# Two-layer graph attention network followed by a mixture-of-experts feed-forward block

A Trainium2 kernel in raw Bass, and a series of changes to it. Each change is traced through the code, then its result is given.

The kernel projects nodes, aggregates messages over edges sorted into 128-node tiles, does so again for a second layer, and then runs the experts; the check's inputs give NG = 20 groups of eight tiles and D = 256. In `phase_aggregate` GpSimd gathers source rows into `gat`, SP loads `own` and, in layer 2, `res`, VectorE builds the selection matrices, scores and weights, ScalarE takes the exponentials, and TensorE does the transposes, the score sums in `small` and the weighted sums in `sump`. `groups` gives VectorE, ScalarE and TensorE one schedule: in `body(g)`, step u runs `tile` for group g, `weigh` for group g + 1 and `select` for group g + 2. The SBUF buffers `sources`, `gat`, `own`, `sel`, `ex`, `w` and `res` rotate over three slots. Counting semaphores such as `sums_ready`, `agg_ready`, `ad_ready` and `w_ready` order the engines, and the `Chain` objects order dependent VectorE instructions.

## The inputs

The reference program's inputs, by name, type and shape:

~~~text
x: float32 [20000, 256]
src: int32 [10000]
dst: int32 [10000]
L0_gnn_W1: float32 [256, 256]
L0_gnn_att_src1: float32 [4, 64]
L0_gnn_att_dst1: float32 [4, 64]
L0_gnn_b1: float32 [256]
L0_gnn_W2: float32 [256, 256]
L0_gnn_att_src2: float32 [1, 256]
L0_gnn_att_dst2: float32 [1, 256]
L0_gnn_b2: float32 [256]
L0_ffn_Wr: float32 [256, 8]
L0_ffn_br: float32 [8]
L0_ffn_W1: float32 [8, 256, 256]
L0_ffn_b1: float32 [8, 256]
L0_ffn_g1: float32 [8, 256]
L0_ffn_be1: float32 [8, 256]
L0_ffn_m1: float32 [8, 256]
L0_ffn_v1: float32 [8, 256]
L0_ffn_W2: float32 [8, 256, 256]
L0_ffn_b2: float32 [8, 256]
L0_ffn_g2: float32 [8, 256]
L0_ffn_be2: float32 [8, 256]
L0_ffn_m2: float32 [8, 256]
L0_ffn_v2: float32 [8, 256]
L0_ffn_Wo: float32 [8, 256, 256]
L0_ffn_bo: float32 [8, 256]
~~~

## The kernel

This version passes the check below. Parts that the changes do not touch are left out, as marked.

~~~python
import numpy as np
import concourse.bass as bass
from concourse import mybir
from contextlib import ExitStack
F32 = mybir.dt.float32
F32R = mybir.dt.float32r
BF16 = mybir.dt.bfloat16
I32 = mybir.dt.int32
ALU = mybir.AluOpType
ACT = mybir.ActivationFunctionType
AX = mybir.AxisListType
P = 128
LN_EPS = 1e-5
BN_EPS = 1e-3
SLOPE = 0.2
BIG = 3e38
NOWHERE = 1 << 20
TILE = 128
GROUP = 8
SUPER = 4
def ring(eng, count, front, back, slots=2):
    front(0, 0, 0)
    for i in range(slots):
        front(i + 1, (i + 1) % slots, (i + 1) // slots)
        back(i, i, 0)
    turns = (count - 1) // slots
    if turns > 1:
        with eng.Fori(1, turns) as k:
            for q in range(slots):
                front(slots * k + q + 1, (q + 1) % slots, k + (q + 1) // slots)
                back(slots * k + q, q, k)
    for i in range(slots * turns, count):
        if i + 1 < count:
            front(i + 1, (i + 1) % slots, (i + 1) // slots)
        back(i, i % slots, i // slots)
def wait_count(eng, sem, count):
    if isinstance(count, int) and count <= 0:
        return
    eng.wait_ge(sem, count)
def hold(eng, sem, count, passed):
    eng.wait_ge(sem, count)
    eng.sem_inc(passed, 1)
# ... lines 43 to 51 left out
    def __init__(self, eng, sem, per_round):
        self.eng, self.sem, self.per_round, self.n, self.base = eng, sem, per_round, 0, 0
    def round(self, i):
        self.base, self.n = i * self.per_round, 0
    def link(self, ins):
        self.n += 1
        ins.then_inc(self.sem, 1)
        self.eng.wait_ge(self.sem, self.base + self.n)
    def close(self):
        assert self.n == self.per_round, (self.n, self.per_round)
def gnn_ffn(nc, x, src, dst, W1, as1, ad1, b1, W2, as2, ad2, b2, Wr, br,
            fW1, fb1, g1, be1, m1, v1, fW2, fb2, g2, be2, m2, v2, Wo, bo, out):
    N, D = x.shape
    E = src.shape[0]
    HEADS, CH = as1.shape
    HID = HEADS * CH
    NE, _, FH = fW1.shape
    KD = D // P
    KH = FH // P
    SROWS = P * SUPER
    NSUPER = -(-N // SROWS)
    TAIL = N - (NSUPER - 1) * SROWS
    NT = NSUPER * SROWS // TILE
    NG = NT // GROUP
    NPAD = NT * TILE
    EROWS = 125
    ECOLS = E // EROWS
# ... lines 79 to 82 left out
    def dram(name, shape, dt=F32):
        return nc.dram_tensor(name, shape, dt, kind="Internal").ap()
# ... lines 85 to 90 left out
    def sem(name, ctx=top):
        return ctx.enter_context(nc.semaphore(name))
    def sb(ctx, name, shape, dt=F32):
        return ctx.enter_context(nc.sbuf_tensor(name, shape, dt))
    def ps(ctx, name, shape, dt=F32):
        return ctx.enter_context(nc.psum_tensor(name, shape, dt))
# ... lines 97 to 125 left out
def row_view(table, i, rows=P * SUPER, per=SUPER):
    return table[bass.ds(i * P * SUPER, rows), :].rearrange("(p j) d -> p j d", j=per)
def phase_edges_and_layer1(v):
    nc, sem, sb, ps = v["nc"], v["sem"], v["sb"], v["ps"]
    N, D, E, HEADS, CH, HID, NE, FH = (v[n] for n in ("N", "D", "E", "HEADS", "CH", "HID", "NE", "FH"))
    KD, KH, NSUPER, TAIL, NT, EROWS, ECOLS, NPAD = (v[n] for n in ("KD", "KH", "NSUPER", "TAIL", "NT", "EROWS", "ECOLS", "NPAD"))
# ... lines 132 to 137 left out
    HCOLS = W1COLS
    with ExitStack() as ctx:
        S = lambda name: sem("a_" + name, ctx)
# ... lines 141 to 159 left out
        KHID = HID // P
# ... lines 161 to 189 left out
        def _(sp):
            sp.wait_ge(const_ready, 1)
            sp.dma_start(ends[:, 0, :], v["src"].rearrange("(p c) -> p c", c=ECOLS)).then_inc(ends_loaded, 16)
            sp.dma_start(ends[:, 1, :], v["dst"].rearrange("(p c) -> p c", c=ECOLS)).then_inc(ends_loaded, 16)
            body = (EROWS - 1) * ECOLS
            sp.dma_start(ends[0:EROWS - 1, 2, :], v["dst"][1:1 + body].rearrange("(p c) -> p c", c=ECOLS)).then_inc(ends_loaded, 16)
            sp.dma_start(ends[EROWS - 1:EROWS, 2, 0:ECOLS - 1],
                         v["dst"][1 + body:E].rearrange("(p c) -> p c", p=1)).then_inc(ends_loaded, 16)
            sp.dma_start(edge_list[E:E + TILE, :].rearrange("(o e) t -> o e t", o=1), pad[:]).then_inc(list_stored, 16)
            def load(i, b, k):
                wait_count(sp, z_ready, i - 3)
                if isinstance(i, int) and i == last:
                    src = row_view(x, i, TAIL)
                    sp.dma_start(xin[b][0:TAIL // SUPER], src).then_inc(x_loaded[b], 16)
                else:
                    sp.dma_start(xin[b][:], row_view(x, i)).then_inc(x_loaded[b], 16)
            def fill_windows(i, b, k):
                if isinstance(i, int) and i == 0:
                    sp.wait_ge(pairs_ready, 1)
                    sp.dma_start(edge_list[0:E, :].rearrange("(p c) t -> p c t", c=ECOLS), pairs[:]).then_inc(list_stored, 16)
                    sp.wait_ge(list_stored, 32)
                    sp.wait_ge(starts_ready, 1)
                for j in range(NT // NSUPER):
                    t = i * (NT // NSUPER) + j
                    first = sp.value_load(starts_i[0:1, bass.ds(t, 1)], min_val=0, max_val=E)
                    sp.dma_start(windows[:, bass.ds(t, 1), :],
                                 edge_list[bass.ds(first, TILE), :].unsqueeze(1)).then_inc(window_loaded, 16)
            ring(sp, NSUPER, load, fill_windows, 4)
            sp.wait_ge(window_loaded, 16 * NT)
            for b in range(4):
                sp.wait_ge(h_stored[b], 16 * (NSUPER // 4))
# ... lines 221 to 256 left out
            def power(i, b, k):
                pool.wait_ge(var_ready, i + 1)
                nc.gpsimd.tensor_tensor(rstd[b % 2][:], vare[b % 2][:], eps_half[:, 0:SUPER], ALU.pow).then_inc(rstd_ready, 1)
# ... lines 260 to 265 left out
        def _(act):
# ... lines 267 to 295 left out
            def evac_h(i, b, k):
                if not (isinstance(i, int) and i < 2):
                    act.wait_ge(h_stored[(b - 2) % 4], 16 * (k if b < 2 else k + 1))
                for j in range(SUPER):
                    act.wait_ge(h_ready, i * SUPER + j + 1)
                    nc.scalar.activation(hrow[b % 2][:, j, :], hp[j % 2][:, 0:HCOLS], ACT.Copy).then_inc(hrow_ready, 1)
            ring(act, NSUPER, evac_zT, evac_h, 4)
        @block.vector
        def _(dve):
# ... lines 305 to 337 left out
            def moments(i, b, k):
# ... lines 339 to 347 left out
                chain.close()
                nc.vector.tensor_scalar(vare[b % 2][:], mv[b % 2][:, :, 1], LN_EPS, None, ALU.add).then_inc(var_ready, 1)
            def normalise(i, b, k):
                dve.wait_ge(rstd_ready, i + 1)
# ... lines 352 to 358 left out
        def _(pe):
# ... lines 360 to 364 left out
            nc.tensor.matmul(cnt_p[:, NT:NT + 1], ones_bf[0:EROWS, :], falls_any[:], start=True, stop=True,
                             skip_group_check=True).then_inc(counted, 1)
            pe.wait_ge(params_loaded, 16 * (KD + KHID + 2 * HEADS + 2 * (D // P) + 4))
            pe.wait_ge(const_ready, 1)
# ... lines 369 to 387 left out
            def transpose_z(i, b, k):
                pe.wait_ge(z_ready, i + 1)
                wait_count(pe, zT_ready, i - 1)
                for j in range(SUPER):
                    for c in range(KD):
                        ins = nc.tensor.transpose(zTp[b % 2][:, c, j * P:(j + 1) * P], z[b % 2][:, j, c * P:(c + 1) * P], ident[:])
                ins.then_inc(zTp_ready, 1)
            def project(i, b, k):
                pe.wait_ge(zT_ready, i + 1)
                for j in range(SUPER):
                    wait_count(pe, hrow_ready, i * SUPER + j - 1)
                    for c in range(KD):
                        ins = nc.tensor.matmul(hp[j % 2][:, 0:HCOLS], zT[b % 2][:, c, j * P:(j + 1) * P], W1x[:, c, :],
                                               start=(c == 0), stop=(c == KD - 1))
                    ins.then_inc(h_ready, 1)
            ring(pe, NSUPER, transpose_z, project, 4)
def phase_edge_by_edge(v, layer):
    nc, sem, sb = v["nc"], v["sem"], v["sb"]
    E, NT = v["E"], v["NT"]
    H = v["HEADS"] if layer == 1 else 1
    F = v["HID"] if layer == 1 else v["D"]
    COLS = v["W1COLS"] if layer == 1 else v["W2COLS"]
    C = F // H
    table = v["h1_table"] if layer == 1 else v["h2_table"]
    state, edge_list, bad_i = v["softmax_state"], v["edge_list"], v["bad_i"]
    saved = v["saved_rows"]
    with ExitStack() as ctx:
        S = lambda name: sem(f"s{layer}_" + name, ctx)
        T = lambda name, shape, dt=F32: sb(ctx, f"s{layer}_" + name, shape, dt)
# ... lines 417 to 427 left out
        w = T("w", [1, 2, H])
        add = T("add", [1, F])
        edges_loaded, parts_loaded, first_ready, state_stored = (
            S(n) for n in ("edges_loaded", "parts_loaded", "first_ready", "state_stored"))
# ... lines 432 to 435 left out
        def _(sp):
            with sp.If(sp.value_load(bad_i[0:1, 0:1], min_val=0, max_val=1) > 0):
                sp.dma_start(edges[:], edge_list[0:E, :].unsqueeze(0)).then_inc(edges_loaded, 16)
                with sp.Fori(0, NT) as t:
                    sp.dma_start(parts[:], table[bass.ds(t * P, P), F:F + 2 * H].rearrange("p (s h) -> p s h", s=2)).then_inc(parts_loaded, 16)
                    sp.dma_start(saved[bass.ds(t * P, P), 0:COLS], table[bass.ds(t * P, P), :]).then_inc(state_stored, 16)
                    sp.wait_ge(first_ready, t + 1)
                    sp.dma_start(state[bass.ds(t * P, P), 0:2 * H].rearrange("p (s h) -> p s h", s=2), first[:]).then_inc(state_stored, 16)
                    sp.wait_ge(state_stored, 32 * t + 32)
                    sp.sem_inc(passed, 1)
                sp.wait_ge(edges_loaded, 16)
                with sp.Fori(0, E) as e:
                    s = sp.value_load(edges[0:1, bass.ds(e, 1), 0], min_val=0, max_val=v["N"] - 1)
                    d = sp.value_load(edges[0:1, bass.ds(e, 1), 1], min_val=0, max_val=v["N"] - 1)
                    sp.dma_start(src_row[:], saved[bass.ds(s, 1), 0:COLS]).then_inc(rows_loaded, 16)
                    sp.dma_start(row[:], table[bass.ds(d, 1), :]).then_inc(rows_loaded, 16)
                    sp.dma_start(st[:], state[bass.ds(d, 1), 0:2 * H].rearrange("p (s h) -> p s h", s=2)).then_inc(rows_loaded, 16)
                    sp.wait_ge(row_ready, e + 1)
                    sp.dma_start(table[bass.ds(d, 1), :], row[:]).then_inc(rows_stored, 16)
                    sp.dma_start(state[bass.ds(d, 1), 0:2 * H].rearrange("p (s h) -> p s h", s=2), st[:]).then_inc(rows_stored, 16)
                    sp.wait_ge(rows_stored, 32 * e + 32)
                    sp.sem_inc(passed, 1)
        @block.scalar
        def _(act):
            with act.If(act.value_load(bad_i[0:1, 0:1], min_val=0, max_val=1) > 0):
                with act.Fori(0, E) as e:
                    act.wait_ge(df_ready, e + 1)
                    nc.scalar.activation(ex[:], df[:], ACT.Exp).then_inc(ex_ready, 1)
        @block.vector
        def _(dve):
            with dve.If(dve.value_load(bad_i[0:1, 0:1], min_val=0, max_val=1) > 0):
                init = Chain(dve, dve_chain, 1)
                with dve.Fori(0, NT) as t:
                    init.round(t)
                    dve.wait_ge(parts_loaded, 16 * t + 16)
                    init.link(nc.vector.tensor_tensor(first[:, 0], parts[:, 0], parts[:, 1], ALU.add))
                    nc.vector.scalar_tensor_tensor(out=first[:, 0], in0=first[:, 0], scalar=SLOPE, in1=first[:, 0],
                                                   op0=ALU.mult, op1=ALU.max)
                    nc.vector.memset(first[:, 1], 1.0).then_inc(first_ready, 1)
                chain = Chain(dve, dve_edge, 9)
                with dve.Fori(0, E) as e:
                    chain.round(e)
                    heads = lambda t: t[:, 0:F].rearrange("p (h c) -> p h c", h=H)
                    wide = lambda t: t.unsqueeze(2).broadcast_to([1, H, C])
                    dve.wait_ge(rows_loaded, 48 * e + 48)
                    chain.link(nc.vector.tensor_tensor(score[:], src_row[:, F:F + H], row[:, F + H:F + 2 * H], ALU.add))
                    chain.link(nc.vector.scalar_tensor_tensor(out=score[:], in0=score[:], scalar=SLOPE, in1=score[:],
                                                              op0=ALU.mult, op1=ALU.max))
                    chain.link(nc.vector.tensor_tensor(top[:], st[:, 0], score[:], ALU.max))
                    nc.vector.tensor_tensor(df[:, 0], st[:, 0], top[:], ALU.subtract)
                    nc.vector.tensor_tensor(df[:, 1], score[:], top[:], ALU.subtract).then_inc(df_ready, 1)
                    dve.wait_ge(ex_ready, e + 1)
                    chain.link(nc.vector.tensor_tensor(w[:, 0], st[:, 1], ex[:, 0], ALU.mult))
                    chain.link(nc.vector.tensor_tensor(st[:, 1], w[:, 0], ex[:, 1], ALU.add))
                    chain.link(nc.vector.tensor_scalar(st[:, 0], top[:], 1.0, None, ALU.mult))
                    chain.link(nc.vector.reciprocal(inv[:], st[:, 1]))
                    nc.vector.tensor_tensor(w[:, 0], w[:, 0], inv[:], ALU.mult)
                    chain.link(nc.vector.tensor_tensor(w[:, 1], ex[:, 1], inv[:], ALU.mult))
                    nc.vector.tensor_tensor(heads(add), heads(src_row), wide(w[:, 1]), ALU.mult)
                    chain.link(nc.vector.tensor_tensor(heads(row), heads(row), wide(w[:, 0]), ALU.mult))
                    nc.vector.tensor_tensor(row[:, 0:F], row[:, 0:F], add[:], ALU.add).then_inc(row_ready, 1)
                    chain.close()
def phase_aggregate(v, layer):
    nc, sem, sb, ps = v["nc"], v["sem"], v["sb"], v["ps"]
    N, D, NG = (v[n] for n in ("N", "D", "NG"))
    H = v["HEADS"] if layer == 1 else 1
    F = v["HID"] if layer == 1 else D
    COLS = v["W1COLS"] if layer == 1 else v["W2COLS"]
    C = F // H
    table = v["h1_table"] if layer == 1 else v["h2_table"]
    ident, iota_row, windows, place = v["ident"], v["iota_row"], v["windows"], v["place"]
    KF = F // P
    R = GROUP * H
    ROWS = GROUP * TILE
    SLOTS = 3
    OC = v["W2COLS"] if layer == 1 else D
    AD, ROW, MAX, NEW, SUM = 0, 2 * R, 2 * R + 2 * P, 3 * R + 2 * P, 4 * R + 2 * P
    assert SUM + 2 * R <= 512
    with ExitStack() as ctx:
        S = lambda name: sem(f"g{layer}_" + name, ctx)
        T = lambda name, shape, dt=F32: sb(ctx, f"g{layer}_" + name, shape, dt)
        sources = [T(f"sources{b}", [P, GROUP], I32) for b in range(SLOTS)]
        gat = [T(f"gat{b}", [P, GROUP, COLS]) for b in range(SLOTS)]
        own = [T(f"own{b}", [P, GROUP, COLS]) for b in range(SLOTS)]
        sel = [T(f"sel{b}", [P, GROUP, TILE]) for b in range(SLOTS)]
        selT = T("selT", [P, GROUP, P])
        ad = T("ad", [P, GROUP, 2, H])
# ... lines 523 to 527 left out
        run = T("run", [R, P])
        back_t = T("back_t", [R, P])
        mx = T("mx", [P, GROUP, H])
        df = T("df", [P, 2, GROUP, H])
        ex = [T(f"ex{b}", [P, GROUP, 2, H]) for b in range(SLOTS)]
        w = [T(f"w{b}", [P, 2, GROUP, H]) for b in range(SLOTS)]
        res = [T(f"res{b}", [P, GROUP, OC]) for b in range(SLOTS)]
        bad_far = T("bad_far", [P, 1])
        if layer == 2:
            part = [T(f"part{q}", [P, F]) for q in range(2)]
        else:
            agg = [T(f"agg{q}", [P, F]) for q in range(2)]
            aggT = [T(f"aggT{q}", [P, KF, P]) for q in range(2)]
        selp = ps(ctx, f"g{layer}_selp", [P, GROUP, P])
        small = ps(ctx, f"g{layer}_small", [P, 512])
        sump = [ps(ctx, f"g{layer}_sump{q}", [P, 512]) for q in range(2)]
        if layer == 1:
            aggp = [ps(ctx, f"g1_aggp{q}", [P, 512]) for q in range(2)]
            outp = ps(ctx, "g1_outp", [P, 512])
        gathered = [S(f"gathered{b}") for b in range(SLOTS)]
        own_loaded = [S(f"own_loaded{b}") for b in range(SLOTS)]
        res_stored = [S(f"res_stored{b}") for b in range(SLOTS)]
        place_ready, sel_ready, selp_ready, selT_ready, ad_ready = (
            S(n) for n in ("place_ready", "sel_ready", "selp_ready", "selT_ready", "ad_ready"))
        sc_ready, rows_ready, runs_ready, max_ready, df_ready, exp_ready, msg_ready = (
            S(n) for n in ("sc_ready", "rows_ready", "runs_ready", "max_ready", "df_ready", "exp_ready", "msg_ready"))
        wsum_ready, w_ready = S("wsum_ready"), S("w_ready")
        sums_ready, agg_ready, dve_chain, tile_chain = (S(n) for n in ("sums_ready", "agg_ready", "dve_chain", "tile_chain"))
        if layer == 1:
            aggp_ready, aggT_ready, outp_ready, out_taken = (S(n) for n in ("aggp_ready", "aggT_ready", "outp_ready", "out_taken"))
        else:
            xb_ready = S("xb_ready")
        pool_chain, bad_ready = S("pool_chain"), S("bad_ready")
        block = ctx.enter_context(nc.Block())
        def tile_rows(table, g, rows=ROWS):
            return table[bass.ds(g * ROWS, rows), :].rearrange("(j p) d -> p j d", p=P)
        def groups(eng, select, weigh, tile, after=0):
            def body(g, b, k):
                for u in range(GROUP + after):
                    tile(g, b, k, u)
                    if u < GROUP and not (isinstance(g, int) and g + 1 >= NG):
                        weigh(g + 1, (b + 1) % SLOTS, k + (b + 1) // SLOTS, u)
                    if u < GROUP and not (isinstance(g, int) and g + 2 >= NG):
                        select(g + 2, (b + 2) % SLOTS, u)
            for u in range(GROUP):
                select(0, 0, u)
            for u in range(GROUP):
                weigh(0, 0, 0, u)
                select(1, 1, u)
            turns = (NG - 2) // SLOTS
            for g in range(SLOTS):
                body(g, g, 0)
            if turns > 1:
                with eng.Fori(1, turns) as k:
                    for b in range(SLOTS):
                        body(SLOTS * k + b, b, k)
            for g in range(SLOTS * turns, NG):
                body(g, g % SLOTS, g // SLOTS)
        @block.sync
        def _(sp):
            def load(g, b, k):
                wait_count(sp, agg_ready, (g - 2) * GROUP)
                sp.dma_start(own[b][:], tile_rows(table, g)).then_inc(own_loaded[b], 16)
                if layer == 2:
                    if not (isinstance(g, int) and g < SLOTS):
                        sp.wait_ge(res_stored[b], 16 * k)
                    if isinstance(g, int) and g == NG - 1:
                        full = (N - g * ROWS) // P
                        rest = N - g * ROWS - full * P
                        sp.dma_start(res[b][:, 0:full], tile_rows(v["x"], g, full * P)).then_inc(own_loaded[b], 16)
                        sp.dma_start(res[b][0:rest, full], v["x"][N - rest:N, :]).then_inc(own_loaded[b], 16)
                    else:
                        sp.dma_start(res[b][:], tile_rows(v["x"], g)).then_inc(own_loaded[b], 16)
            def store(g, b, k):
                if layer == 1:
                    sp.wait_ge(out_taken, (g + 1) * GROUP)
                    sp.dma_start(tile_rows(v["h2_table"], g), res[b][:]).then_inc(res_stored[b], 16)
                else:
                    sp.wait_ge(agg_ready, (g + 1) * GROUP)
                    sp.dma_start(tile_rows(v["x2_table"], g), res[b][:]).then_inc(res_stored[b], 16)
            ring(sp, NG, load, stores_later(store, NG, SLOTS), SLOTS)
            for b in range(SLOTS):
                sp.wait_ge(res_stored[b], 16 * ((NG - b + SLOTS - 1) // SLOTS))
        own_dmas = 1 if layer == 1 else 2
        def own_count(g, k):
            more = 1 if layer == 2 and isinstance(g, int) and g == NG - 1 else 0
            return 16 * own_dmas * k + 16 * (own_dmas + more)
        @block.gpsimd
        def _(pool):
            nc.gpsimd.memset(news[:], 1.0).then_inc(place_ready, 1)
            def gather(g, b, k):
                wait_count(pool, sums_ready, (g - 2) * GROUP)
                nc.gpsimd.tensor_copy(sources[b][:], windows[:, bass.ds(g * GROUP, GROUP), 0]).then_inc(pool_chain, 1)
                hold(pool, pool_chain, g + 1, v["waits_passed"])
                for j in range(GROUP):
                    pool.indirect_dma_start(gat[b][:, j, :], None, table,
                                            bass.IndirectOffsetOnAxis(ap=sources[b][:, j:j + 1], axis=0)).then_inc(gathered[b], 16)
            def residual(g, b, k):
                if layer == 2:
                    pool.wait_ge(own_loaded[b], own_count(g, k))
                    nc.gpsimd.tensor_tensor(res[b][:], res[b][:], v["b2_row"][:].unsqueeze(1).broadcast_to([P, GROUP, D]),
                                            ALU.add).then_inc(xb_ready, 1)
            ring(pool, NG, gather, residual, SLOTS)
        @block.scalar
        def _(act):
            def select(g, b, u):
                if u == 7:
                    act.wait_ge(selp_ready, g + 1)
                    wait_count(act, ad_ready, g)
                    for q in range(2):
                        ins = nc.scalar.activation(selT[:, q * 4:q * 4 + 4, :], selp[:, q * 4:q * 4 + 4, :], ACT.Copy)
                    ins.then_inc(selT_ready, 1)
            def weigh(g, b, k, u):
                if u == 3:
                    act.wait_ge(df_ready, g + 1)
                    nc.scalar.activation(ex[b][:].rearrange("p j s h -> p s j h"), df[:], ACT.Exp).then_inc(exp_ready, 1)
            def tile(g, b, k, u):
                if layer == 2:
                    return
                n = g * GROUP + u
                if 1 <= u <= GROUP:
                    act.wait_ge(aggp_ready, n)
                    for c in range(KF):
                        ins = nc.scalar.activation(aggT[(u - 1) % 2][:, c, :], aggp[(u - 1) % 2][:, c * P:(c + 1) * P], ACT.Relu,
                                                   bias=v["b1_col"][:, c:c + 1])
                    ins.then_inc(aggT_ready, 1)
                if u >= 2:
                    act.wait_ge(outp_ready, n - 1)
                    if u == 2 and not (isinstance(g, int) and g < SLOTS):
                        act.wait_ge(res_stored[b], 16 * k)
                    nc.scalar.activation(res[b][:, u - 2, :], outp[:, 0:OC], ACT.Copy).then_inc(out_taken, 1)
            groups(act, select, weigh, tile, 2)
        @block.vector
        def _(dve):
            nc.vector.tensor_scalar(bad_far[:], v["bad"][:], float(NOWHERE), None, ALU.mult).then_inc(bad_ready, 1)
            dve.wait_ge(bad_ready, 1)
            nc.vector.scalar_tensor_tensor(out=place[:], in0=windows[:, :, 1], scalar=bad_far[:, 0:1], in1=v["tile_base"][:],
                                           op0=ALU.add, op1=ALU.subtract).then_inc(place_ready, 1)
            dve.wait_ge(place_ready, 2)
            chain = Chain(dve, dve_chain, 10)
            chain_t = Chain(dve, tile_chain, 2 if layer == 1 else 1)
            heads = lambda t: t.rearrange("p (h c) -> p h c", h=H)
            def select(g, b, u):
                if u == 6:
                    wait_count(dve, sums_ready, (g - 2) * GROUP)
                    for j in range(GROUP):
                        ins = nc.vector.tensor_scalar(sel[b][:, j, :], iota_row[:], place[:, bass.ds(g * GROUP + j, 1)], None,
                                                      ALU.is_equal)
                    ins.then_inc(sel_ready, 1)
            def weigh(g, b, k, u):
                if u == 1:
                    chain.round(g)
                    dve.wait_ge(ad_ready, g + 1)
                    chain.link(nc.vector.tensor_copy(ad[:], small[:, AD:AD + 2 * R].rearrange("p (j s h) -> p j s h", j=GROUP, s=2)))
                    nc.vector.tensor_scalar(rep[:], place[:, bass.ds(g * GROUP, GROUP)].unsqueeze(2).broadcast_to([P, GROUP, H]),
                                            1.0, None, ALU.mult)
                    dve.wait_ge(gathered[b], 16 * GROUP * k + 16 * GROUP)
                    nc.vector.tensor_tensor(sc[:, 0], gat[b][:, :, F:F + H], ad[:, :, 1, :], ALU.add)
                    chain.link(nc.vector.tensor_tensor(sc[:, 1], ad[:, :, 0, :], ad[:, :, 1, :], ALU.add))
                    nc.vector.scalar_tensor_tensor(out=sc[:], in0=sc[:], scalar=SLOPE, in1=sc[:], op0=ALU.mult,
                                                   op1=ALU.max).then_inc(sc_ready, 1)
                if u == 2:
                    dve.wait_ge(rows_ready, g + 1)
                    chain.link(nc.vector.tensor_copy(rows_t[:], small[0:R, ROW:ROW + 2 * P].rearrange("r (s e) -> r s e", s=2)))
                    chain.link(nc.vector.tensor_tensor(news[:, 1:P], rows_t[:, 1, 1:P], rows_t[:, 1, 0:P - 1], ALU.not_equal))
                    chain.link(nc.vector.tensor_scalar(pen[:], news[:, 0:P + 1], -BIG, None, ALU.mult))
                    chain.link(nc.vector.tensor_tensor_scan(run[:], pen[:, 0:P], rows_t[:, 0, :], -BIG, ALU.add, ALU.max))
                    nc.vector.tensor_tensor_scan(back_t[:, ::-1], pen[:, 1:P + 1][:, ::-1], run[:, ::-1], -BIG, ALU.add,
                                                 ALU.max).then_inc(runs_ready, 1)
                if u == 3:
                    dve.wait_ge(max_ready, g + 1)
                    chain.link(nc.vector.tensor_tensor(mx[:], small[:, MAX:MAX + R].rearrange("p (j h) -> p j h", j=GROUP), sc[:, 1], ALU.max))
                    chain.link(nc.vector.tensor_tensor(df[:], sc[:], mx[:].unsqueeze(1).broadcast_to([P, 2, GROUP, H]), ALU.subtract))
                    nc.vector.tensor_scalar(df[:], df[:], 0.0, None, ALU.min).then_inc(df_ready, 1)
                if u == 4:
                    dve.wait_ge(exp_ready, g + 1)
                    nc.vector.scalar_tensor_tensor(
                        out=ex[b][:, :, 1, :], in0=ex[b][:, :, 1, :], scalar=-1.0,
                        in1=small[:, NEW:NEW + R].rearrange("p (j h) -> p j h", j=GROUP), op0=ALU.add, op1=ALU.mult)
                    nc.vector.tensor_tensor(
                        gat[b][:, :, 0:F].rearrange("p j (h c) -> p j h c", h=H), gat[b][:, :, 0:F].rearrange("p j (h c) -> p j h c", h=H),
                        ex[b][:, :, 0, :].unsqueeze(3).broadcast_to([P, GROUP, H, C]), ALU.mult).then_inc(msg_ready, 1)
                if u == 6:
                    sums = small[:, SUM:SUM + 2 * R].rearrange("p (j s h) -> p s j h", j=GROUP, s=2)
                    dve.wait_ge(wsum_ready, g + 1)
                    chain.link(nc.vector.tensor_scalar(w[b][:, 0], sums[:, 1], 1.0, None, ALU.add))
                    chain.link(nc.vector.tensor_tensor(w[b][:, 1], w[b][:, 0], sums[:, 0], ALU.add))
                    nc.vector.reciprocal(w[b][:, 1], w[b][:, 1]).then_inc(w_ready, 1)
                    chain.close()
            def tile(g, b, k, u):
                chain_t.round(g * GROUP + u)
                mine, q = own[b][:, u, 0:F], u % 2
                if u == 0:
                    dve.wait_ge(w_ready, g + 1)
                    if layer == 2:
                        dve.wait_ge(xb_ready, g + 1)
                if layer == 1:
                    wait_count(dve, aggp_ready, g * GROUP + u - 1)
                    chain_t.link(nc.vector.tensor_tensor(heads(agg[q][:]), heads(mine),
                                                         w[b][:, 0, u, :].unsqueeze(2).broadcast_to([P, H, C]), ALU.mult))
                dve.wait_ge(sums_ready, g * GROUP + u + 1)
                if layer == 1:
                    chain_t.link(nc.vector.tensor_tensor(agg[q][:], sump[q][:, 0:F], agg[q][:], ALU.add))
                    nc.vector.tensor_tensor(heads(agg[q][:]), heads(agg[q][:]), w[b][:, 1, u, :].unsqueeze(2).broadcast_to([P, H, C]),
                                            ALU.mult).then_inc(agg_ready, 1)
                else:
                    chain_t.link(nc.vector.scalar_tensor_tensor(out=part[q][:], in0=mine, scalar=w[b][:, 0, u, 0:1],
                                                                in1=sump[q][:, 0:F], op0=ALU.mult, op1=ALU.add))
                    nc.vector.scalar_tensor_tensor(out=res[b][:, u, :], in0=part[q][:], scalar=w[b][:, 1, u, 0:1],
                                                   in1=res[b][:, u, :], op0=ALU.mult, op1=ALU.add).then_inc(agg_ready, 1)
                chain_t.close()
            groups(dve, select, weigh, tile)
        @block.tensor
        def _(pe):
            def select(g, b, u):
                if u == 7:
                    pe.wait_ge(sel_ready, g + 1)
                    wait_count(pe, selT_ready, g)
                    for j in range(GROUP):
                        ins = nc.tensor.transpose(selp[:, j, :], sel[b][:, j, :], ident[:])
                    ins.then_inc(selp_ready, 1)
            def weigh(g, b, k, u):
                if u == 0:
                    pe.wait_ge(selT_ready, g + 1)
                    pe.wait_ge(own_loaded[b], own_count(g, k))
                    wait_count(pe, w_ready, g)
                    for j in range(GROUP):
                        ins = nc.tensor.matmul(small[:, AD + j * 2 * H:AD + (j + 1) * 2 * H], selT[:, j, :], own[b][:, j, F:F + 2 * H],
                                               start=True, stop=True)
                    ins.then_inc(ad_ready, 1)
                if u == 2:
                    pe.wait_ge(sc_ready, g + 1)
                    nc.tensor.transpose(small[0:R, ROW:ROW + P], sc[:, 0].rearrange("p j h -> p (j h)"), ident[:])
                    nc.tensor.transpose(small[0:R, ROW + P:ROW + 2 * P], rep[:].rearrange("p j h -> p (j h)"), ident[:]).then_inc(rows_ready, 1)
                if u == 3:
                    hold(pe, runs_ready, g + 1, v["waits_passed"])
                    nc.tensor.transpose(small[:, MAX:MAX + R], back_t[:], ident[0:R, 0:R])
                    nc.tensor.transpose(small[:, NEW:NEW + R], news[:, 0:P], ident[0:R, 0:R]).then_inc(max_ready, 1)
                if u == 5:
                    pe.wait_ge(msg_ready, g + 1)
                    for j in range(GROUP):
                        ins = nc.tensor.matmul(small[:, SUM + j * 2 * H:SUM + (j + 1) * 2 * H], sel[b][:, j, :],
                                               ex[b][:, j].rearrange("p s h -> p (s h)"), start=True, stop=True)
                    ins.then_inc(wsum_ready, 1)
            def tile(g, b, k, u):
                n = g * GROUP + u
                if u < GROUP:
                    wait_count(pe, agg_ready, n - 1)
                    nc.tensor.matmul(sump[u % 2][:, 0:F], sel[b][:, u, :], gat[b][:, u, 0:F], start=True, stop=True).then_inc(sums_ready, 1)
                if layer == 2:
                    return
                if 1 <= u <= GROUP:
                    q = (u - 1) % 2
                    pe.wait_ge(agg_ready, n)
                    wait_count(pe, aggT_ready, n - 2)
                    for c in range(KF):
                        ins = nc.tensor.transpose(aggp[q][:, c * P:(c + 1) * P], agg[q][:, c * P:(c + 1) * P], ident[:])
                    ins.then_inc(aggp_ready, 1)
                if u >= 2:
                    q = u % 2
                    pe.wait_ge(aggT_ready, n - 1)
                    wait_count(pe, out_taken, n - 2)
                    for c in range(KF):
                        ins = nc.tensor.matmul(outp[:, 0:OC], aggT[q][:, c, :], v["W2x"][:, c, :],
                                               start=(c == 0), stop=(c == KF - 1))
                    ins.then_inc(outp_ready, 1)
            groups(pe, select, weigh, tile, 0 if layer == 2 else 2)
def phase_experts(v):
    nc, sem, sb, ps = v["nc"], v["sem"], v["sb"], v["ps"]
    D, NE, FH, KD, KH, NSUPER, TAIL = (v[n] for n in ("D", "NE", "FH", "KD", "KH", "NSUPER", "TAIL"))
    ident, wh, wl, scale, shift = v["ident"], v["wh"], v["wl"], v["scale"], v["shift"]
    last = NSUPER - 1
    with ExitStack() as ctx:
        S = lambda name: sem("e_" + name, ctx)
        T = lambda name, shape, dt=F32: sb(ctx, "e_" + name, shape, dt)
# ... lines 803 to 818 left out
        h_lo = [T(f"h{l}_lo", [P, KH, SUPER * P], F32R) for l in (1, 2)]
        up = [ps(ctx, f"e_u{l}", [P, KH, 512]) for l in (1, 2)]
        yp = ps(ctx, "e_y", [P, SUPER, D])
        misc = ps(ctx, "e_misc", [P, 2, 512])
        x_loaded = [S(f"x_loaded{b}") for b in range(2)]
        out_stored = [S(f"out_stored{b}") for b in range(2)]
# ... lines 825 to 831 left out
        y_ready, y_taken, tot_ready = S("y_ready"), S("y_taken"), S("tot_ready")
        width = lambda i: 1 if isinstance(i, int) and i == last else SUPER
        HALVES = 2
        halves = lambda i: 1 if isinstance(i, int) and i == last else HALVES
        def half_count(i, e, q):
            if isinstance(i, int) and i == last:
                return last * NE * HALVES + e + 1
            return (i * NE + e) * HALVES + q + 1
        def experts(eng, ahead, step):
            def body(i, b, k):
                for e in range(NE):
                    step(i, b, k, e)
                    if not (isinstance(i, int) and i == last):
                        ahead(i + 1, 1 - b, k + b, e)
# ... lines 846 to 849 left out
            body(1, 1, 0)
            turns = (NSUPER - 1) // 2
            with eng.Fori(1, turns) as k:
                body(2 * k, 0, k)
                body(2 * k + 1, 1, k)
            for i in range(2 * turns, NSUPER):
                body(i, i % 2, i // 2)
        block = ctx.enter_context(nc.Block())
        @block.sync
        def _(sp):
            def load(i, b, k):
                wait_count(sp, acc_ready, i - 1)
                if isinstance(i, int) and i == last:
                    sp.dma_start(xin[b][:, 0:1, :], row_view(v["x2_table"], i, P, 1)).then_inc(x_loaded[b], 16)
                else:
                    sp.dma_start(xin[b][:], row_view(v["x2_table"], i)).then_inc(x_loaded[b], 16)
            def store(i, b, k):
                sp.wait_ge(y_taken, half_count(i, NE - 1, halves(i) - 1))
                if isinstance(i, int) and i == last:
                    sp.dma_start(row_view(v["out"], i, TAIL, 1), acc[b][0:TAIL, 0:1, :]).then_inc(out_stored[b], 16)
                else:
                    sp.dma_start(row_view(v["out"], i), acc[b][:]).then_inc(out_stored[b], 16)
            ring(sp, NSUPER, load, stores_later(store, NSUPER))
            for b in range(2):
                sp.wait_ge(out_stored[b], 16 * (NSUPER // 2))
        @block.gpsimd
        def _(pool):
            def power(i, b, k):
                pool.wait_ge(var_ready, i + 1)
                nc.gpsimd.tensor_tensor(rstd[:], vare[:], v["eps_half"][:, 0:SUPER], ALU.pow).then_inc(rstd_ready, 1)
            ring(pool, NSUPER, power, lambda i, b, k: None)
        @block.scalar
        def _(act):
            def ahead(i, b, k, n):
                w = width(i) * P
                if n == 3:
                    act.wait_ge(zT_ready, i + 1)
                    for c in range(KD):
                        ins = nc.scalar.activation(z_hi[b][:, c, 0:w], misc[:, c, 0:w], ACT.Copy)
                    ins.then_inc(z_hi_ready, 1)
                if n == 5:
                    act.wait_ge(exp_in, i + 1)
                    nc.scalar.activation(share[b][:], logit[:], ACT.Exp).then_inc(exp_ready, 1)
            def relu(l, i, e, last_w):
                for c in range(KH):
                    act.wait_ge(u_ready[l], (i * NE + e) * KH + c + 1)
                    for o in (h[l], h_hi[l]):
                        ins = nc.scalar.activation(o[:, c, 0:last_w], up[l][:, c, 0:last_w], ACT.Relu,
                                                   bias=shift[l][:, e, c:c + 1], scale=scale[l][:, e, c:c + 1])
                    ins.then_inc(hi_ready[l], 1)
            def step(i, b, k, e):
                if e >= 0:
                    relu(1, i, e, width(i) * P)
                if e + 1 < NE:
                    relu(0, i, e + 1, width(i) * P)
                elif not (isinstance(i, int) and i == last):
                    relu(0, i + 1, 0, width(i + 1) * P)
            experts(act, ahead, step)
        @block.vector
        def _(dve):
            chain = Chain(dve, dve_chain, 5)
            def ahead(i, b, k, n):
                w = width(i)
                if n == 0:
# ... lines 914 to 921 left out
                    chain.link(ins)
                    nc.vector.tensor_scalar(vare[:], mv[:, :, 1], LN_EPS, None, ALU.add).then_inc(var_ready, 1)
                if n == 1:
                    dve.wait_ge(rstd_ready, i + 1)
# ... lines 926 to 942 left out
                if n == 5:
# ... lines 944 to 947 left out
                    nc.vector.tensor_tensor(share[b][:, 0:w], share[b][:, 0:w], tot[:, 0:w].unsqueeze(2).broadcast_to([P, w, NE]),
                                            ALU.mult).then_inc(share_ready, 1)
                    chain.close()
                if n == 6:
                    dve.wait_ge(shareT_p, i + 1)
                    nc.vector.tensor_copy(shareT[:, 0:w * P], misc[0:NE, 1, 0:w * P]).then_inc(shareT_ready, 1)
                if n == 7:
# ... lines 955 to 957 left out
                    both = misc[:].rearrange("p q (j d) -> p (q j) d", d=D)
                    nc.vector.tensor_tensor(acc[b][:, 0:w], both[:, 0:w], xin[b][:, 0:w], ALU.add).then_inc(acc_ready, 1)
            def low(l, i, e, w):
                for c in range(KH):
# ... lines 962 to 1050 left out
_INS = ["x", "src", "dst", "L0_gnn_W1", "L0_gnn_att_src1", "L0_gnn_att_dst1", "L0_gnn_b1", "L0_gnn_W2", "L0_gnn_att_src2",
# ... lines 1052 to 1054 left out
def kernel(**inputs):
# ... lines 1056 to 1061 left out
    for name in _INS:
        a = _np.ascontiguousarray(inputs[name])
        arrays[f"in_{name}"] = a
        args.append(nc.dram_tensor(f"in_{name}", a.shape, _mybir.dt.from_np(a.dtype), kind="ExternalInput").ap())
    shape = inputs["x"].shape
    args.append(nc.dram_tensor("out_0", shape, _mybir.dt.float32, kind="ExternalOutput").ap())
# ... lines 1068 to 1071 left out
~~~

## The check

Each version is built for the chip and then run in the instruction-level simulator with its race detector on. The run must end, and the outputs must be finite and agree with the reference within bounds. A version can fail by a data race (a PSUM bank conflict among them), a semaphore race, a deadlock, NaN or inf, wrong values, a read of memory that it has not written, or a refusal by the build. The simulator fills memory that was never written with NaN and refuses most reads of bytes that still belong to an earlier tile.

## Change 1, to the kernel above

~~~diff
--- before.py
+++ after.py
@@ -540,10 +540,15 @@
             aggT = [T(f"aggT{q}", [P, KF, P]) for q in range(2)]
         selp = ps(ctx, f"g{layer}_selp", [P, GROUP, P])
         small = ps(ctx, f"g{layer}_small", [P, 512])
-        sump = [ps(ctx, f"g{layer}_sump{q}", [P, 512]) for q in range(2)]
+        SUMS = 2 if layer == 1 else GROUP
         if layer == 1:
+            sump = [ps(ctx, f"g1_sump{q}", [P, 512]) for q in range(SUMS)]
             aggp = [ps(ctx, f"g1_aggp{q}", [P, 512]) for q in range(2)]
             outp = ps(ctx, "g1_outp", [P, 512])
+            sum_of = lambda u: sump[u % SUMS][:, 0:F]
+        else:
+            sump = ps(ctx, "g2_sump", [P, SUMS, F])
+            sum_of = lambda u: sump[:, u, :]
         gathered = [S(f"gathered{b}") for b in range(SLOTS)]
         own_loaded = [S(f"own_loaded{b}") for b in range(SLOTS)]
         res_stored = [S(f"res_stored{b}") for b in range(SLOTS)]
@@ -727,12 +732,12 @@
                                                          w[b][:, 0, u, :].unsqueeze(2).broadcast_to([P, H, C]), ALU.mult))
                 dve.wait_ge(sums_ready, g * GROUP + u + 1)
                 if layer == 1:
-                    chain_t.link(nc.vector.tensor_tensor(agg[q][:], sump[q][:, 0:F], agg[q][:], ALU.add))
+                    chain_t.link(nc.vector.tensor_tensor(agg[q][:], sum_of(u), agg[q][:], ALU.add))
                     nc.vector.tensor_tensor(heads(agg[q][:]), heads(agg[q][:]), w[b][:, 1, u, :].unsqueeze(2).broadcast_to([P, H, C]),
                                             ALU.mult).then_inc(agg_ready, 1)
                 else:
                     chain_t.link(nc.vector.scalar_tensor_tensor(out=part[q][:], in0=mine, scalar=w[b][:, 0, u, 0:1],
-                                                                in1=sump[q][:, 0:F], op0=ALU.mult, op1=ALU.add))
+                                                                in1=sum_of(u), op0=ALU.mult, op1=ALU.add))
                     nc.vector.scalar_tensor_tensor(out=res[b][:, u, :], in0=part[q][:], scalar=w[b][:, 1, u, 0:1],
                                                    in1=res[b][:, u, :], op0=ALU.mult, op1=ALU.add).then_inc(agg_ready, 1)
                 chain_t.close()
@@ -771,9 +776,10 @@
                     ins.then_inc(wsum_ready, 1)
             def tile(g, b, k, u):
                 n = g * GROUP + u
-                if u < GROUP:
-                    wait_count(pe, agg_ready, n - 1)
-                    nc.tensor.matmul(sump[u % 2][:, 0:F], sel[b][:, u, :], gat[b][:, u, 0:F], start=True, stop=True).then_inc(sums_ready, 1)
+                for t in ((u,) if layer == 1 else range(GROUP) if u == 0 else ()):
+                    if t < GROUP:
+                        wait_count(pe, agg_ready, g * GROUP + t - SUMS + 1)
+                        nc.tensor.matmul(sum_of(t), sel[b][:, t, :], gat[b][:, t, 0:F], start=True, stop=True).then_inc(sums_ready, 1)
                 if layer == 2:
                     return
                 if 1 <= u <= GROUP:
~~~

In layer 2 the change replaces the two `sump` buffers with one eight-slice PSUM tensor and issues all eight aggregation matmuls at `u == 0`. Two things are to be checked: whether the `agg_ready` count covers the last read of the slice that each matmul overwrites, and whether no matmul into `sum_of(t)` writes a PSUM bank while VectorE reads another slice of it.

In layer 2 `SUMS` is 8, so `wait_count(pe, agg_ready, g * GROUP + t - SUMS + 1)` asks for 8(g - 1) + t + 1 finished tiles. VectorE raises `agg_ready` once per tile, on the instruction after the linked read of `sum_of(u)`. Tile t of group g - 1 is number 8(g - 1) + t + 1, so the overwritten slice itself has been read.

A slice is F = 256 floats, 1 KiB, so slices 0 and 1 fill one 2 KiB bank. In group 0 the counts run from -7 to 0 and `wait_count` returns at once, so TensorE streams all eight matmuls. The first raises `sums_ready` to 1. VectorE's tile 0 waits for `g * GROUP + u + 1` = 1 and reads slice 0 while the second matmul writes slice 1. The Trainium skill's page "PSUM — Partial Sum Buffer" counts that as a collision even at disjoint columns.

A second fault lies at t = 6 of group 1, which waits for 7 tiles while tile 7 may still read slice 7. It needs a second group, so group 0 is met first.

Verdict: it fails with a data race.

Result: the version failed with a data race.

~~~text
PsumBankConflict: PSUM bank conflict (core 0): DVE READ(g2_sump) and the earlier PE WRITE(g2_sump) both use PSUM bank 3, partitions 0-31, and nothing orders them: the earlier instruction is PE instruction #2135 and engine DVE is only synchronized with PE instructions through #2134. Two engines may not access one 2048-byte PSUM bank within the same 32-partition quadrant at the same time, reads included and whether or not their bytes overlap (here partitions 0-127 on PE and 0-127 on DVE): the bank is one single-ported RAM per partition and the hardware does not arbitrate. On trn2 the NEFF runs to completion and NRT reports TRAINIUM_NC_ERROR_TYPE_PSUM_COLLISION (NRT_EXEC_COMPLETED_WITH_ERR, code 1004), a colliding read can return corrupted data and a colliding Activation or DVE write is mostly dropped; measured for every pairing of a PE write, an Activation read or write and a DVE read or write in one block, clean across quadrants and across banks. Order the two with a semaphore wait, or put them on different banks. (neuron-cc's scheduler fences such pairs, in a pass concourse does not run; Tile serializes the accesses to each PSUM bank.)
[cut]
~~~

## Change 2, to the kernel above

~~~diff
--- before.py
+++ after.py
@@ -540,10 +540,15 @@
             aggT = [T(f"aggT{q}", [P, KF, P]) for q in range(2)]
         selp = ps(ctx, f"g{layer}_selp", [P, GROUP, P])
         small = ps(ctx, f"g{layer}_small", [P, 512])
-        sump = [ps(ctx, f"g{layer}_sump{q}", [P, 512]) for q in range(2)]
+        SUMS = 2 if layer == 1 else GROUP
         if layer == 1:
+            sump = [ps(ctx, f"g1_sump{q}", [P, 512]) for q in range(SUMS)]
             aggp = [ps(ctx, f"g1_aggp{q}", [P, 512]) for q in range(2)]
             outp = ps(ctx, "g1_outp", [P, 512])
+            sum_of = lambda u: sump[u % SUMS][:, 0:F]
+        else:
+            sump = ps(ctx, "g2_sump", [P, SUMS, F])
+            sum_of = lambda u: sump[:, u, :]
         gathered = [S(f"gathered{b}") for b in range(SLOTS)]
         own_loaded = [S(f"own_loaded{b}") for b in range(SLOTS)]
         res_stored = [S(f"res_stored{b}") for b in range(SLOTS)]
@@ -568,13 +573,13 @@
                     if u < GROUP and not (isinstance(g, int) and g + 1 >= NG):
                         weigh(g + 1, (b + 1) % SLOTS, k + (b + 1) // SLOTS, u)
                     if u < GROUP and not (isinstance(g, int) and g + 2 >= NG):
-                        select(g + 2, (b + 2) % SLOTS, u)
+                        select(g + 2, (b + 2) % SLOTS, k + (b + 2) // SLOTS, u)
             for u in range(GROUP):
-                select(0, 0, u)
+                select(0, 0, 0, u)
             for u in range(GROUP):
                 weigh(0, 0, 0, u)
-                select(1, 1, u)
-            turns = (NG - 2) // SLOTS
+                select(1, 1, 0, u)
+            turns = (NG - 3) // SLOTS
             for g in range(SLOTS):
                 body(g, g, 0)
             if turns > 1:
@@ -630,8 +635,8 @@
             ring(pool, NG, gather, residual, SLOTS)
         @block.scalar
         def _(act):
-            def select(g, b, u):
-                if u == 7:
+            def select(g, b, k, u):
+                if u == 6:
                     act.wait_ge(selp_ready, g + 1)
                     wait_count(act, ad_ready, g)
                     for q in range(2):
@@ -667,8 +672,8 @@
             chain = Chain(dve, dve_chain, 10)
             chain_t = Chain(dve, tile_chain, 2 if layer == 1 else 1)
             heads = lambda t: t.rearrange("p (h c) -> p h c", h=H)
-            def select(g, b, u):
-                if u == 6:
+            def select(g, b, k, u):
+                if u == 5:
                     wait_count(dve, sums_ready, (g - 2) * GROUP)
                     for j in range(GROUP):
                         ins = nc.vector.tensor_scalar(sel[b][:, j, :], iota_row[:], place[:, bass.ds(g * GROUP + j, 1)], None,
@@ -725,29 +730,28 @@
                     wait_count(dve, aggp_ready, g * GROUP + u - 1)
                     chain_t.link(nc.vector.tensor_tensor(heads(agg[q][:]), heads(mine),
                                                          w[b][:, 0, u, :].unsqueeze(2).broadcast_to([P, H, C]), ALU.mult))
-                dve.wait_ge(sums_ready, g * GROUP + u + 1)
+                dve.wait_ge(sums_ready, g * GROUP + (u if layer == 1 else u | 1) + 1)
                 if layer == 1:
-                    chain_t.link(nc.vector.tensor_tensor(agg[q][:], sump[q][:, 0:F], agg[q][:], ALU.add))
+                    chain_t.link(nc.vector.tensor_tensor(agg[q][:], sum_of(u), agg[q][:], ALU.add))
                     nc.vector.tensor_tensor(heads(agg[q][:]), heads(agg[q][:]), w[b][:, 1, u, :].unsqueeze(2).broadcast_to([P, H, C]),
                                             ALU.mult).then_inc(agg_ready, 1)
                 else:
                     chain_t.link(nc.vector.scalar_tensor_tensor(out=part[q][:], in0=mine, scalar=w[b][:, 0, u, 0:1],
-                                                                in1=sump[q][:, 0:F], op0=ALU.mult, op1=ALU.add))
+                                                                in1=sum_of(u), op0=ALU.mult, op1=ALU.add))
                     nc.vector.scalar_tensor_tensor(out=res[b][:, u, :], in0=part[q][:], scalar=w[b][:, 1, u, 0:1],
                                                    in1=res[b][:, u, :], op0=ALU.mult, op1=ALU.add).then_inc(agg_ready, 1)
                 chain_t.close()
             groups(dve, select, weigh, tile)
         @block.tensor
         def _(pe):
-            def select(g, b, u):
-                if u == 7:
+            def select(g, b, k, u):
+                if u == 6:
                     pe.wait_ge(sel_ready, g + 1)
                     wait_count(pe, selT_ready, g)
                     for j in range(GROUP):
                         ins = nc.tensor.transpose(selp[:, j, :], sel[b][:, j, :], ident[:])
                     ins.then_inc(selp_ready, 1)
-            def weigh(g, b, k, u):
-                if u == 0:
+                if u == 7:
                     pe.wait_ge(selT_ready, g + 1)
                     pe.wait_ge(own_loaded[b], own_count(g, k))
                     wait_count(pe, w_ready, g)
@@ -755,11 +759,12 @@
                         ins = nc.tensor.matmul(small[:, AD + j * 2 * H:AD + (j + 1) * 2 * H], selT[:, j, :], own[b][:, j, F:F + 2 * H],
                                                start=True, stop=True)
                     ins.then_inc(ad_ready, 1)
-                if u == 2:
+            def weigh(g, b, k, u):
+                if u == 1:
                     pe.wait_ge(sc_ready, g + 1)
                     nc.tensor.transpose(small[0:R, ROW:ROW + P], sc[:, 0].rearrange("p j h -> p (j h)"), ident[:])
                     nc.tensor.transpose(small[0:R, ROW + P:ROW + 2 * P], rep[:].rearrange("p j h -> p (j h)"), ident[:]).then_inc(rows_ready, 1)
-                if u == 3:
+                if u == 2:
                     hold(pe, runs_ready, g + 1, v["waits_passed"])
                     nc.tensor.transpose(small[:, MAX:MAX + R], back_t[:], ident[0:R, 0:R])
                     nc.tensor.transpose(small[:, NEW:NEW + R], news[:, 0:P], ident[0:R, 0:R]).then_inc(max_ready, 1)
@@ -771,9 +776,10 @@
                     ins.then_inc(wsum_ready, 1)
             def tile(g, b, k, u):
                 n = g * GROUP + u
-                if u < GROUP:
-                    wait_count(pe, agg_ready, n - 1)
-                    nc.tensor.matmul(sump[u % 2][:, 0:F], sel[b][:, u, :], gat[b][:, u, 0:F], start=True, stop=True).then_inc(sums_ready, 1)
+                for t in ((u,) if layer == 1 else range(GROUP) if u == 0 else ()):
+                    if t < GROUP:
+                        wait_count(pe, agg_ready, g * GROUP + t - 1 if layer == 1 else (g - 1) * GROUP + (t | 1) + 1)
+                        nc.tensor.matmul(sum_of(t), sel[b][:, t, :], gat[b][:, t, 0:F], start=True, stop=True).then_inc(sums_ready, 1)
                 if layer == 2:
                     return
                 if 1 <= u <= GROUP:
~~~

The change packs layer 2's sums into one PSUM tensor with pairwise waits, moves several `select` and `weigh` steps earlier, and shortens the `Fori`. Two things are to be checked: whether every wait of TensorE's `select` and `weigh` is met by work that needs nothing TensorE issues later, and whether the `sums_ready` and `agg_ready` counts keep both engines out of one `sump` bank.

In `body(g)` TensorE's `weigh` at 1 needs `sc_ready` from VectorE's step 1, which uses `ad` sums issued in `body(g - 1)`. Its step 2 needs `runs_ready`, which VectorE raises after `rows_ready`. Step 5 needs `msg_ready` from VectorE's step 4, behind ScalarE's step 3. `select` at 6 needs `sel_ready` from VectorE's step 5 and `selT_ready` for group g + 1 from ScalarE's step 6 of `body(g - 1)`. At 7, `selT_ready` and `w_ready` come from step 6 of ScalarE and VectorE, and the load of group g + 2 waits for `agg_ready` 8g, which TensorE's own tile waits have already passed; in layer 2 its `res` part also waits for the store of group g - 1, which asks for the same count. None of these needs a later TensorE instruction. The moved steps keep their own waits, which order the reuse of `selp`, `selT` and `small` as before. `turns` is 17 // 3 = 5, so the `Fori` covers groups 3 to 14 and its `select` stops at 16; `own_count` gets group 19 as an integer.

Two 1 KiB slices share a bank. VectorE reads slice u after 8g + (u | 1) + 1 sums, both matmuls of the pair. Matmul t waits for 8(g - 1) + (t | 1) + 1 tiles, each counted after its linked `sump` read. Both slices of a bank therefore change hands together.

Verdict: it passes the check.

Result: the version passed the check.

## Change 3, on top of change 2

~~~diff
--- before.py
+++ after.py
@@ -680,7 +680,7 @@
                                                       ALU.is_equal)
                     ins.then_inc(sel_ready, 1)
             def weigh(g, b, k, u):
-                if u == 1:
+                if u == 0:
                     chain.round(g)
                     dve.wait_ge(ad_ready, g + 1)
                     chain.link(nc.vector.tensor_copy(ad[:], small[:, AD:AD + 2 * R].rearrange("p (j s h) -> p j s h", j=GROUP, s=2)))
~~~

The change moves VectorE's first `weigh` step, which copies `ad` and computes `rep` and `sc`, from `u == 1` to `u == 0`. Two things are to be checked: whether `ad_ready` and `gathered[b]` can reach their counts without work that VectorE issues later, and whether the previous group's reads of `ad`, `rep` and `sc` are finished when the step overwrites them.

TensorE raises `ad_ready` for group g + 1 in `select` at `u == 7` of `body(g - 1)`. Its wait there for `w_ready` >= g + 1 is met by VectorE's `weigh(g, ...)` at `u == 6` of the same body, ahead of the moved step in VectorE's order. `gathered[b]` for group g + 1 needs `sums_ready` >= 8(g - 1), the sums of group g - 2, which TensorE issued in `body(g - 2)`. For group 0, VectorE has built `sel` in `select(0, 0, 0, u)` before the first `weigh`, so `ad_ready` reaches 1.

TensorE's transposes of the old `sc` and `rep` raise `rows_ready`, which VectorE awaited at `u == 2` of the previous body. VectorE's reads of `sc` for `mx` and `df` are both linked at `u == 3`, and its in-place `scalar_tensor_tensor` on `sc` raises `sc_ready`, which those transposes awaited. `ad` is read only by the two adds into `sc`, ahead of the instruction that raises `sc_ready`, and `rows_ready` follows from that. In the bank of `small`, TensorE's next write at `u == 1` waits for `sc_ready`, raised after the linked `ad` copy. Nothing old is still being read when the step runs.

Verdict: it passes the check.

Result: the version passed the check.

## Change 4, on top of change 3

~~~diff
--- before.py
+++ after.py
@@ -573,13 +573,13 @@
                     if u < GROUP and not (isinstance(g, int) and g + 1 >= NG):
                         weigh(g + 1, (b + 1) % SLOTS, k + (b + 1) // SLOTS, u)
                     if u < GROUP and not (isinstance(g, int) and g + 2 >= NG):
-                        select(g + 2, (b + 2) % SLOTS, k + (b + 2) // SLOTS, u)
+                        select(g + 2, (b + 2) % SLOTS, u)
             for u in range(GROUP):
-                select(0, 0, 0, u)
+                select(0, 0, u)
             for u in range(GROUP):
                 weigh(0, 0, 0, u)
-                select(1, 1, 0, u)
-            turns = (NG - 3) // SLOTS
+                select(1, 1, u)
+            turns = (NG - 2) // SLOTS
             for g in range(SLOTS):
                 body(g, g, 0)
             if turns > 1:
@@ -635,8 +635,8 @@
             ring(pool, NG, gather, residual, SLOTS)
         @block.scalar
         def _(act):
-            def select(g, b, k, u):
-                if u == 6:
+            def select(g, b, u):
+                if u == 7:
                     act.wait_ge(selp_ready, g + 1)
                     wait_count(act, ad_ready, g)
                     for q in range(2):
@@ -672,15 +672,15 @@
             chain = Chain(dve, dve_chain, 10)
             chain_t = Chain(dve, tile_chain, 2 if layer == 1 else 1)
             heads = lambda t: t.rearrange("p (h c) -> p h c", h=H)
-            def select(g, b, k, u):
-                if u == 5:
+            def select(g, b, u):
+                if u == 6:
                     wait_count(dve, sums_ready, (g - 2) * GROUP)
                     for j in range(GROUP):
                         ins = nc.vector.tensor_scalar(sel[b][:, j, :], iota_row[:], place[:, bass.ds(g * GROUP + j, 1)], None,
                                                       ALU.is_equal)
                     ins.then_inc(sel_ready, 1)
             def weigh(g, b, k, u):
-                if u == 0:
+                if u == 1:
                     chain.round(g)
                     dve.wait_ge(ad_ready, g + 1)
                     chain.link(nc.vector.tensor_copy(ad[:], small[:, AD:AD + 2 * R].rearrange("p (j s h) -> p j s h", j=GROUP, s=2)))
@@ -744,14 +744,15 @@
             groups(dve, select, weigh, tile)
         @block.tensor
         def _(pe):
-            def select(g, b, k, u):
-                if u == 6:
+            def select(g, b, u):
+                if u == 7:
                     pe.wait_ge(sel_ready, g + 1)
                     wait_count(pe, selT_ready, g)
                     for j in range(GROUP):
                         ins = nc.tensor.transpose(selp[:, j, :], sel[b][:, j, :], ident[:])
                     ins.then_inc(selp_ready, 1)
-                if u == 7:
+            def weigh(g, b, k, u):
+                if u == 0:
                     pe.wait_ge(selT_ready, g + 1)
                     pe.wait_ge(own_loaded[b], own_count(g, k))
                     wait_count(pe, w_ready, g)
@@ -759,12 +760,11 @@
                         ins = nc.tensor.matmul(small[:, AD + j * 2 * H:AD + (j + 1) * 2 * H], selT[:, j, :], own[b][:, j, F:F + 2 * H],
                                                start=True, stop=True)
                     ins.then_inc(ad_ready, 1)
-            def weigh(g, b, k, u):
-                if u == 1:
+                if u == 2:
                     pe.wait_ge(sc_ready, g + 1)
                     nc.tensor.transpose(small[0:R, ROW:ROW + P], sc[:, 0].rearrange("p j h -> p (j h)"), ident[:])
                     nc.tensor.transpose(small[0:R, ROW + P:ROW + 2 * P], rep[:].rearrange("p j h -> p (j h)"), ident[:]).then_inc(rows_ready, 1)
-                if u == 2:
+                if u == 3:
                     hold(pe, runs_ready, g + 1, v["waits_passed"])
                     nc.tensor.transpose(small[:, MAX:MAX + R], back_t[:], ident[0:R, 0:R])
                     nc.tensor.transpose(small[:, NEW:NEW + R], news[:, 0:P], ident[0:R, 0:R]).then_inc(max_ready, 1)
~~~

The change restores the original `select` and `weigh` positions, signatures and `turns` formula, and keeps layer 2's packed `sump` with its pairwise waits. Two things are to be checked: whether the restored step order lets every engine's waits be met while TensorE issues all layer 2 sums at `u == 0`, and whether `own_count` receives the last group only as an integer.

At `u == 0` of `body(g)` TensorE's sums wait for `agg_ready` up to 8g, VectorE's tile 7 of group g - 1, whose sums were issued in `body(g - 1)`. The `ad` matmuls then need `selT_ready` g + 2, from ScalarE's step 7 there, and `w_ready` g + 1, from VectorE's step 6 there. They also need the load of group g + 1, which waits for `agg_ready` 8(g - 1), and in layer 2 for the store of group g - 2, which asks for the same count. After that the signals alternate: `sc_ready` at 1, `rows_ready` and `runs_ready` at 2, `max_ready`, `df_ready` and `exp_ready` at 3, `msg_ready` at 4, `wsum_ready` at 5, `w_ready` and `sel_ready` at 6, `selp_ready` at 7. Beyond the gather of group g + 1, which waits for `sums_ready` 8(g - 1), each needs only earlier signals. Slice u is read after 8g + (u | 1) + 1 sums, and matmul t waits for 8(g - 1) + (t | 1) + 1 tiles, so a bank's two slices change hands together.

`own_count` is called by TensorE's `weigh` and GpSimd's `residual`. `turns` is 18 // 3 = 6, so the `Fori` covers groups 3 to 17 and `weigh` there stops at 18. In `ring`, 19 // 3 = 6 leaves `back` of 18 and 19 outside the loop. Group 19 arrives as an integer, and 192 + 48 = 240 counts its three DMAs.

Verdict: it passes the check.

Result: the version passed the check.

## Change 5, on top of change 2

~~~diff
--- before.py
+++ after.py
@@ -579,7 +579,7 @@
             for u in range(GROUP):
                 weigh(0, 0, 0, u)
                 select(1, 1, 0, u)
-            turns = (NG - 3) // SLOTS
+            turns = (NG - 2) // SLOTS
             for g in range(SLOTS):
                 body(g, g, 0)
             if turns > 1:
~~~

The change computes `turns` in `groups` from `NG - 2` instead of `NG - 3`, which sets how many groups the `Fori` covers. Two things are to be checked: whether `select(g + 2, ...)` inside the `Fori` never reaches group `NG - 1`, and whether TensorE's `own_loaded[b]` wait through `own_count` counts every DMA issued for the group it reads.

`turns` is (20 - 2) // 3 = 6, so `eng.Fori(1, turns)` runs k = 1 to 5 and covers groups 3 to 17. At k = 5, b = 2 the body is group 17, and `select(g + 2, (b + 2) % SLOTS, k + (b + 2) // SLOTS, u)` handles group 19, which is NG - 1, on slot 1 with k = 6. Inside the loop that g is an expression, not an integer.

`own_count` adds its extra DMA only under `isinstance(g, int)`, so in layer 2 TensorE's `u == 7` step waits for 32 * 6 + 32 = 224. Six earlier groups put 192 on `own_loaded[1]`. For group 19 `load` issues three DMAs of 16 each: `own[b]`, the full tiles of `res[b]`, and the remaining rows. They end at 240, and any two of them give 224. The Trainium skill's page "DMA: Bandwidth & Descriptors" says completion is not FIFO per issuing engine. The two `res` transfers can therefore satisfy the wait while `own[1]` is still landing, and the `ad` matmuls read `own[1]`. The count does not identify which transfers have arrived.

Verdict: it fails with a semaphore race.

Result: the version failed with a semaphore race.

~~~text
SemaphoreRace: PE (I-7817) waits for semaphore $201 g2_own_loaded1 >= 224, which can be met by SP (I-6131) (incremented it to 208), SP (I-6133) (incremented it to 224) and also by SP (I-6133) (incremented it to 224), SP (I-6134) (incremented it to 240): on hardware the wait may pass after either.
~~~

## Change 6, on top of change 3

~~~diff
--- before.py
+++ after.py
@@ -730,9 +730,9 @@
                     wait_count(dve, aggp_ready, g * GROUP + u - 1)
                     chain_t.link(nc.vector.tensor_tensor(heads(agg[q][:]), heads(mine),
                                                          w[b][:, 0, u, :].unsqueeze(2).broadcast_to([P, H, C]), ALU.mult))
-                dve.wait_ge(sums_ready, g * GROUP + (u if layer == 1 else u | 1) + 1)
+                dve.wait_ge(sums_ready, g * GROUP + u + 1)
                 if layer == 1:
-                    chain_t.link(nc.vector.tensor_tensor(agg[q][:], sum_of(u), agg[q][:], ALU.add))
+                    chain_t.link(nc.vector.tensor_tensor(agg[q][:], sump[q][:, 0:F], agg[q][:], ALU.add))
                     nc.vector.tensor_tensor(heads(agg[q][:]), heads(agg[q][:]), w[b][:, 1, u, :].unsqueeze(2).broadcast_to([P, H, C]),
                                             ALU.mult).then_inc(agg_ready, 1)
                 else:
~~~

The change makes VectorE's `tile` wait for `u + 1` sums of the group in both layers and names layer 1's operand `sump[q][:, 0:F]` directly. Two things are to be checked: whether in layer 2 no matmul writes the bank of `sum_of(u)` while VectorE reads that slice, and whether in layer 1 `sump[q]` is the buffer TensorE's `sum_of(t)` wrote.

In layer 2 `sum_of(u)` is `sump[:, u, :]`, 256 floats or 1 KiB, so slices 0 and 1 share one 2 KiB bank. TensorE issues all eight matmuls at `u == 0`. In group 0 the `agg_ready` count is -8 + (t | 1) + 1, at most 0, and `wait_count` returns at once. Each matmul raises `sums_ready` by 1.

VectorE's tile 0 now waits for `g * GROUP + u + 1` = 1. The first matmul satisfies that, and `scalar_tensor_tensor` reads slice 0 as `in1=sum_of(u)` while the second matmul writes slice 1. `w_ready` and `xb_ready`, the other waits of tile 0, say nothing about that matmul. In later groups t = 0 and t = 1 wait for the same `agg_ready` count, so the second again follows the first unchecked. The count of every even u leaves this gap, though from u = 4 on VectorE's `rows_ready` wait at `u == 2` closes it wherever `weigh` runs; an odd u waits for both matmuls of its bank.

In layer 1 `SUMS` is 2 and `sum_of(t)` is `sump[t % 2][:, 0:F]`. VectorE's q is `u % 2`, so `sump[q][:, 0:F]` is the same buffer, one bank to itself. Layer 2's bank is used by two engines with nothing ordering them.

Verdict: it fails with a data race.

Result: the version failed with a data race.

~~~text
PsumBankConflict: PSUM bank conflict (core 0): DVE READ(g2_sump) and the earlier PE WRITE(g2_sump) both use PSUM bank 3, partitions 0-31, and nothing orders them: the earlier instruction is PE instruction #2143 and engine DVE is only synchronized with PE instructions through #2142. Two engines may not access one 2048-byte PSUM bank within the same 32-partition quadrant at the same time, reads included and whether or not their bytes overlap (here partitions 0-127 on PE and 0-127 on DVE): the bank is one single-ported RAM per partition and the hardware does not arbitrate. On trn2 the NEFF runs to completion and NRT reports TRAINIUM_NC_ERROR_TYPE_PSUM_COLLISION (NRT_EXEC_COMPLETED_WITH_ERR, code 1004), a colliding read can return corrupted data and a colliding Activation or DVE write is mostly dropped; measured for every pairing of a PE write, an Activation read or write and a DVE read or write in one block, clean across quadrants and across banks. Order the two with a semaphore wait, or put them on different banks. (neuron-cc's scheduler fences such pairs, in a pass concourse does not run; Tile serializes the accesses to each PSUM bank.)
[cut]
~~~
